# A change to a kernel

A Trainium2 kernel in raw Bass for eight cores. Each change is traced through the code before it is run; then its result is given, and at the end why.

## The inputs

From the reference program:

~~~python
kernel_name = 'mk_seq_postln_d1_jaxref_r8_d8bcbc'
_drawn_inputs = setup_inputs
def setup_inputs(seed: int=0):
    np.random.seed(seed)
    _w = jnp.asarray
    def _L0_attn_setup():
        import jax, jax.numpy as jnp
        import numpy as np
        NUM_HEADS = 16
        key = jax.random.key(seed)
        ks = jax.random.split(key, 5)
        B, S, D = (2, 256, 128)
        q = jax.random.normal(ks[0], (B, S, D), dtype=jnp.float32)
        k = jax.random.normal(ks[1], (B, S, D), dtype=jnp.float32)
        v = jax.random.normal(ks[2], (B, S, D), dtype=jnp.float32)
        in_w = jax.random.normal(ks[3], (3 * D, D), dtype=jnp.float32) * 0.02
        qkv_bias = jnp.zeros((3 * D,), dtype=jnp.float32)
        out_w = jax.random.normal(ks[4], (D, D), dtype=jnp.float32) * 0.02
        out_b = jnp.zeros((D,), dtype=jnp.float32)
        return {'q': q, 'k': k, 'v': v, 'in_w': in_w, 'qkv_bias': qkv_bias, 'out_w': out_w, 'out_b': out_b}
    _L0_attn_in = _L0_attn_setup()
    def _L0_ffn_setup():
        import jax, jax.numpy as jnp
        import numpy as np
        DIM = 128
        HIDDEN = 384
        SCALE = 1.0 / 127.0
        def _dequant(w_int, dtype):
            return w_int.astype(dtype) * jnp.asarray(SCALE, dtype)
        key = jax.random.key(seed)
        k_x, k_g, k_u, k_d = jax.random.split(key, 4)
        x = jax.random.normal(k_x, (4, 256, DIM), dtype=jnp.float32)
        w_gate = jax.random.randint(k_g, (HIDDEN, DIM), -127, 128, dtype=jnp.int32)
        w_up = jax.random.randint(k_u, (HIDDEN, DIM), -127, 128, dtype=jnp.int32)
        w_down = jax.random.randint(k_d, (DIM, HIDDEN), -127, 128, dtype=jnp.int32)
        return {'x': x, 'w_gate': w_gate, 'w_up': w_up, 'w_down': w_down}
    _L0_ffn_in = _L0_ffn_setup()
    _d = {'L0_attn_q': _L0_attn_in['q'], 'L0_attn_k': _L0_attn_in['k'], 'L0_attn_v': _L0_attn_in['v'], 'L0_attn_in_w': _L0_attn_in['in_w'], 'L0_attn_qkv_bias': _L0_attn_in['qkv_bias'], 'L0_attn_out_w': _L0_attn_in['out_w'], 'L0_attn_out_b': _L0_attn_in['out_b'], 'L0_ffn_w_gate': _L0_ffn_in['w_gate'], 'L0_ffn_w_up': _L0_ffn_in['w_up'], 'L0_ffn_w_down': _L0_ffn_in['w_down']}
    _x0 = _d['L0_attn_q']
    _d['L0_attn_q'] = jax.random.normal(jax.random.fold_in(jax.random.key(seed), 1), (8, 512, 128), dtype=_x0.dtype)
    del _x0
    return _d
def setup_inputs(seed=0):
    import zlib
    import numpy as np
    out = dict(_drawn_inputs(seed))
    spreads = {'L0_attn_qkv_bias': (0.0, 0.1), 'L0_attn_out_b': (0.0, 0.1)}
    factors = {'L0_attn_in_w': 8.0}
    for name, (base, spread) in spreads.items():
        noise = np.random.default_rng([zlib.crc32(name.encode()), seed]).standard_normal(out[name].shape)
        drawn = base * np.exp(spread * noise) if base else spread * noise
        out[name] = jnp.asarray(drawn.astype(out[name].dtype))
    for name, factor in factors.items():
        out[name] = (out[name] * factor).astype(out[name].dtype)
    return out
~~~

## The kernel

This version passes the check below. Parts that the changes do not touch are left out, as marked.

~~~python
from contextlib import ExitStack
import numpy as np
import concourse.bass as bass
from concourse import mybir
from concourse.bass_utils import run_bass_kernel_spmd
ALU = mybir.AluOpType
ACT = mybir.ActivationFunctionType
AX = mybir.AxisListType
F32 = mybir.dt.float32
BF16 = mybir.dt.bfloat16
I32 = mybir.dt.int32
NCORES = 8
P = 128
S = 512
D = 128
H = 16
HD = D // H
HID = 384
C = HID // P
J = 4
G = H // J
HALVES = 2
HALF = S // HALVES
NT = HALF // P
KT = S // P
UNITS = HALVES * G
TILES = NT * J
PAIRS = H // 2
SLOTS = 8
SHIFT_SLOT = 6
Q_PART, K_PART = (0, 0, 0, 1, 1, 2), (0, 1, 2, 0, 1, 0)
PARTS = 3
HEAD_ROWS = HD * SLOTS
SHIFT_ROWS = 2 * TILES
OROWS = 32
BANKS = 3
AHEAD = 19
GATE_STEPS = ((UNITS - 2, 7), (UNITS - 1, 0), (UNITS - 1, 1))
TANH_STEPS = ((UNITS - 1, 1), (UNITS - 1, 2), (UNITS - 1, 4))
EPS = 1e-5
WEIGHT_SCALE = 1.0 / 127.0
SCORE_SCALE = 1.0 / float(HD) ** 0.5
TWO_ONES = float(np.uint32(0x3F803F80).view(np.float32))
WQ, WK, BIAS_Q, BIAS_K, LOW, ONES, FIRST = 0, P, 2 * P, 2 * P + 1, 2 * P + 2, 2 * P + 3, 2 * P + 4
WV, WO, V_BIAS, IDENT, O_BIAS, LATER = 0, P, 2 * P, 3 * P, 4 * P, 4 * P + 1
def build_program():
    nc = bass.Bass("TRN2", target_bir_lowering=False)
    first_in = nc.dram_tensor("first_in", [P, FIRST], F32, kind="ExternalInput").ap()
    xT_in = nc.dram_tensor("xT_in", [P, S], F32, kind="ExternalInput").ap()
    later_in = nc.dram_tensor("later_in", [P, LATER], F32, kind="ExternalInput").ap()
    pick_in = nc.dram_tensor("pick_in", [P, 2, 2, PARTS, P], BF16, kind="ExternalInput").ap()
    ffn_in = nc.dram_tensor("ffn_in", [P, 3, HID], I32, kind="ExternalInput").ap()
    out = nc.dram_tensor("out", [S, D], F32, kind="ExternalOutput").ap()
    out_rows = out.rearrange("(h t p) d -> h p t d", h=HALVES, p=P)
    with ExitStack() as ctx:
        def sb(name, shape, dt=F32):
            return ctx.enter_context(nc.sbuf_tensor(name, shape, dt))
        def sem(name):
            return ctx.enter_context(nc.semaphore(name))
        first = sb("first", [P, FIRST])
        xT = sb("xT", [P, S])
        later = sb("later", [P, LATER])
        pick = sb("pick", [P, 2, 2, PARTS, P], BF16)
# ... lines 64 to 67 left out
        q_rest, k_rest = sb("q_rest", [P, S]), sb("k_rest", [P, S])
        q_parts, k_parts = sb("q_parts", [P, SLOTS, S], BF16), sb("k_parts", [P, SLOTS, S], BF16)
        q_stack = sb("q_stack", [P, HALVES, G, 2, HALF], BF16)
# ... lines 71 to 73 left out
        v_rows = sb("v_rows", [P, KT, P])
        v_ones = sb("v_ones", [P, G, KT, J, OROWS])
        neg_max = sb("neg_max", [P, 2, 2, TILES // 2])
        max_twice = sb("max_twice", [P, 2, 2, 2, TILES // 2])
        shift_high = sb("shift_high", [SHIFT_ROWS, P], BF16)
        shift_parts = sb("shift_parts", [SHIFT_ROWS, 2, P], BF16)
        probs = sb("probs", [P, 2, J, S])
        o_raw = sb("o_raw", [P, 2, HALF])
# ... lines 82 to 91 left out
        ps_a = ctx.enter_context(nc.psum_tensor("ps_a", [P, BANKS, S], F32))
        ps_b = ctx.enter_context(nc.psum_tensor("ps_b", [P, BANKS, S], F32))
        ps_o = ctx.enter_context(nc.psum_tensor("ps_o", [P, S], F32))
        ps_m = ctx.enter_context(nc.psum_tensor("ps_m", [P, S], F32))
# ... lines 96 to 100 left out
        q_made, k_made, v_made = sem("q_made"), sem("k_made"), sem("v_made")
        q_first, k_first = sem("q_first"), sem("k_first")
        q_rested, k_rested = sem("q_rested"), sem("k_rested")
        q_second, k_second = sem("q_second"), sem("k_second")
        q_split, k_split = sem("q_split"), sem("k_split")
        q_late_split, q_late_repeated = sem("q_late_split"), sem("q_late_repeated")
        q_repeated, k_repeated = sem("q_repeated"), sem("k_repeated")
# ... lines 108 to 111 left out
        shift_filled = [sem(f"shift_filled{u}") for u in range(UNITS)]
        v_kept, v_filled = sem("v_kept"), sem("v_filled")
        w_scaled, x_bias_added = sem("w_scaled"), sem("x_bias_added")
        a_scored, a_reduced = sem("a_scored"), sem("a_reduced")
        max_repeated, shift_turned, shift_split = sem("max_repeated"), sem("shift_turned"), sem("shift_split")
        b_scored, exp_done, pv_done = sem("b_scored"), sem("exp_done"), sem("pv_done")
        o_kept, o_turned, recip_made, o_rows_made = sem("o_kept"), sem("o_turned"), sem("recip_made"), sem("o_rows_made")
        rows_turned, rows_kept, out_made = sem("rows_turned"), sem("rows_kept"), sem("out_made")
# ... lines 120 to 125 left out
        ident = later[:, IDENT:IDENT + P]
# ... lines 127 to 129 left out
        def place(u):
            return divmod(u, G)
        def head(g, j):
            return (J * g + j) // 2, j % 2
        block = ctx.enter_context(nc.Block())
        @block.sync
        def _(sp):
            sp.dma_start(first[:, :], first_in).then_inc(first_loaded, 16)
# ... lines 138 to 140 left out
            def fill_q(half, p):
                sp.dma_start(q_stack[:, half, p // 2, p % 2, :],
                             q_parts[2 * HD * p:2 * HD * (p + 1), :, HALF * half:HALF * (half + 1)]
                             ).then_inc(q_filled[half][p], 16)
            def fill_k(p):
                sp.dma_start(k_stack[:, p, :], k_parts[2 * HD * p:2 * HD * (p + 1), :, :]).then_inc(k_filled[p], 16)
            def fill_shift(u):
                half, g = place(u)
                sp.wait_ge(shift_split, 2 * u + 2)
                for hh in range(2):
                    row = HEAD_ROWS * hh + SHIFT_SLOT
                    sp.dma_start(q_stack[row:row + 2, half, g, :, :].rearrange("c j s -> c (j s)"),
                                 shift_parts[TILES * hh:TILES * (hh + 1), u % 2, :]).then_inc(shift_filled[u], 16)
            sp.wait_ge(slots_set, 2)
            for p in range(2, PAIRS):
                if p == 2:
# ... lines 157 to 159 left out
                if p == 2:
                    sp.wait_ge(q_repeated, 2)
                    sp.wait_ge(q_split, 1)
                fill_q(0, p)
                if p == 5:
                    fill_shift(0)
            fill_shift(1)
            sp.wait_ge(q_late_repeated, 2)
            sp.wait_ge(q_late_split, 1)
            for g in range(G):
                fill_q(1, 2 * g)
                fill_q(1, 2 * g + 1)
                fill_shift(g + 2)
            fill_shift(2 * G - 2)
            fill_shift(2 * G - 1)
            for half in range(HALVES):
                sp.wait_ge(result_made, half + 1)
                sp.dma_start(out_rows[half], result[:, half, :, :]).then_inc(stored, 16)
            sp.wait_ge(stored, 16 * HALVES)
        @block.tensor
        def _(pe):
            pe.wait_ge(warm_set, 1)
            def keep_warm_in(bank, count):
                for _ in range(count):
                    pe.matmul(bank, warm[:, 0:P], warm[:, :], start=True, stop=True)
# ... lines 185 to 195 left out
            for part, ready in enumerate((k_first, k_second, k_split)):
                pe.wait_ge(ready, 2)
                for p in range(2):
                    last = pe.matmul(ps_a[:, 2 * p, :], pick[:, 1, p, part, :], k_parts[:, part, :],
                                     start=(part == 0), stop=(part == PARTS - 1))
            last.then_inc(k_picked, 1)
            for ready in (q_first, q_second, q_split):
                pe.wait_ge(ready, 1)
            for p in range(2):
                for part in range(PARTS):
                    last = pe.matmul(ps_a[:, 1, cols[p]], pick[:, 0, p, part, :],
                                     q_parts[:, Q_PART.index(part), cols[0]],
                                     start=(part == 0), stop=(part == PARTS - 1))
            last.then_inc(q_picked, 1)
            pe.wait_ge(later_loaded, 16)
            for t in range(KT):
# ... lines 212 to 214 left out
            def score_a(n):
                u, a = divmod(n, TILES)
                (half, g), (t, j) = place(u), divmod(a, J)
                p, hh = head(g, j)
                rows = slice(HEAD_ROWS * hh, HEAD_ROWS * (hh + 1))
                if n < BANKS:
                    pe.wait_ge(k_stacked[p], 1)
                    pe.wait_ge(q_stacked, 1)
                elif u > 0 and t == 0 and j % 2 == 0:
                    pe.wait_ge(q_filled[half][p], 16)
                    if half == 0:
                        pe.wait_ge(k_filled[p], 16)
                if n >= BANKS:
                    pe.wait_ge(a_reduced, n - BANKS + 1)
                pe.matmul(ps_a[:, n % BANKS, :], q_stack[rows, half, g, j // 2, P * t:P * (t + 1)],
                          k_stack[rows, p, :], start=True, stop=True).then_inc(a_scored, 1)
            def score_b(m):
                u, b = divmod(m, TILES)
                (half, g), (kp, j) = place(u), divmod(b, J)
                p, hh = head(g, j)
                rows = slice(HEAD_ROWS * hh, HEAD_ROWS * (hh + 1))
                if b == 0:
                    pe.wait_ge(shift_filled[u], 32)
                if m >= BANKS:
                    pe.wait_ge(exp_done, m - BANKS + 1)
                else:
# ... lines 241 to 246 left out
            def weigh_values(u, kt):
                half, g = place(u)
                kp, i = divmod(kt, 2)
                if i == 0:
                    pe.wait_ge(exp_done, TILES * u + J * (kp + 1))
                if kt == 0:
                    pe.wait_ge(v_filled, g + 1)
                    if u == 0:
                        pe.wait_ge(q_rested, 2)
                    else:
                        pe.wait_ge(o_kept, u)
                for j in range(J):
                    last = pe.matmul(ps_o[OROWS * j:OROWS * (j + 1), 0:HALF], v_ones[:, g, kt, j, :],
                                     probs[:, kp, j, HALF * i:HALF * (i + 1)], start=(kt == 0), stop=(kt == KT - 1))
                if i == 1:
                    last.then_inc(pv_done, 1)
            def turn_shift(u, free):
                pe.wait_ge(max_repeated, u + 1)
                pe.wait_ge(*free)
                pe.transpose(ps_m[0:SHIFT_ROWS, 0:P], max_twice[:, u % 2, :, :, :]
                             .rearrange("p h c n -> p (h c n)"), ident).then_inc(shift_turned, 1)
            def turn_outputs(u, free):
                pe.wait_ge(o_kept, u + 1)
                pe.wait_ge(*free)
                for t in range(NT):
                    last = pe.transpose(ps_m[:, t * P:(t + 1) * P], o_raw[:, u % 2, t * P:(t + 1) * P], ident)
                last.then_inc(o_turned, 1)
            def turn_rows(half, bank, free):
                pe.wait_ge(o_rows_made, G * (half + 1))
                pe.wait_ge(*free)
                for t in range(NT):
                    last = pe.transpose(bank[:, t * P:(t + 1) * P], o_rows[:, half, t, :], ident)
                last.then_inc(rows_turned, 1)
# ... lines 280 to 310 left out
            def down(half, c):
# ... lines 312 to 314 left out
                                     w_ffn[:, 2, c * P:(c + 1) * P], start=False, stop=(c == C - 1))
                if c == C - 1:
                    last.then_inc(down_made, 1)
            for n in range(AHEAD):
                score_a(n)
                if n == TILES + 1:
                    turn_shift(0, (v_kept, 1))
                if n == 0:
                    pe.wait_ge(q_rested, 1)
                if n < AHEAD - 1:
                    keep_warm_in(ps_b[:, BANKS - 1, :], 1 if n else 2)
            for m in range(UNITS * TILES):
                u, s = divmod(m, TILES)
                score_b(m)
                if m + AHEAD < UNITS * TILES:
                    score_a(m + AHEAD)
                if s == 0 and u < UNITS - 1:
                    turn_shift(u + 1, (o_rows_made, u - 1) if u >= 2
                               else (shift_split, 2 * u + 2))
                if s == 2 and u >= 1:
                    for kt in (2, 3):
                        weigh_values(u - 1, kt)
                if (u, s) == (G + 1, 3):
                    turn_rows(0, ps_m, (shift_split, 2 * (u + 2)))
                if s == 5 and u >= 1:
                    turn_outputs(u - 1, (rows_kept, 1) if u == G + 1 else (shift_split, 2 * (u + 2))
                                 if u < UNITS - 1 else (o_rows_made, u - 1))
                if s == 6:
                    for kt in (0, 1):
                        weigh_values(u, kt)
                if (u, s) == (G + 1, 7):
                    residual_in(0, (a_reduced, UNITS * TILES))
                    project_out(0)
                if (u, s) == (G + 2, 5):
# ... lines 349 to 378 left out
        def _(act):
# ... lines 380 to 382 left out
            def first_part(made, n, dst, bank, bias, done):
                act.wait_ge(made, n + 1)
                act.activation(dst, bank[:, 0:HALF], ACT.Identity, bias=bias).then_inc(done, 1)
            def second_part(rested, n, dst, src, done):
                act.wait_ge(rested, n + 1)
                act.copy(dst, src).then_inc(done, 1)
            cols = [slice(HALF * n, HALF * (n + 1)) for n in range(2)]
            bias_q, bias_k = first[:, BIAS_Q:BIAS_Q + 1], first[:, BIAS_K:BIAS_K + 1]
            for n in range(2):
                first_part(k_made, n, k_parts[:, 0, cols[n]], ps_b[:, n, :], bias_k, k_first)
            first_part(q_made, 0, q_parts[:, 0, cols[0]], ps_b[:, 2, :], bias_q, q_first)
            for n in range(2):
                second_part(k_rested, n, k_parts[:, 1, cols[n]], k_rest[:, cols[n]], k_second)
            second_part(q_rested, 0, q_parts[:, 3, cols[0]], q_rest[:, cols[0]], q_second)
            first_part(q_made, 1, q_parts[:, 0, cols[1]], ps_o, bias_q, q_first)
            act.wait_ge(k_picked, 1)
            act.activation(k_stack[:, 0, :], ps_a[:, 0, :], ACT.Identity, bias=first[:, ONES:ONES + 1]
                           ).then_inc(k_stacked[0], 1)
            act.wait_ge(q_picked, 1)
            act.copy(q_stack[:, 0, 0, :, :].rearrange("p j s -> p (j s)"), ps_a[:, 1, :]).then_inc(q_stacked, 1)
            act.wait_ge(v_made, 1)
            act.copy(v_rows[:, :, :].rearrange("p t n -> p (t n)"), ps_m[:, :]).then_inc(v_kept, 1)
            second_part(q_rested, 1, q_parts[:, 3, cols[1]], q_rest[:, cols[1]], q_second)
            act.copy(q_parts[:, 1:3, cols[1]], q_parts[:, 0:1, cols[1]].to_broadcast([P, 2, HALF])
                     ).then_inc(q_late_repeated, 1)
            act.wait_ge(q_second, 2)
            act.copy(q_parts[:, 4, cols[1]], q_parts[:, 3, cols[1]]).then_inc(q_late_repeated, 1)
            act.wait_ge(ffn_loaded, 16)
            for w, scale in enumerate((WEIGHT_SCALE, WEIGHT_SCALE, 0.5 * WEIGHT_SCALE)):
                act.mul(w_ffn[:, w, :], w_int[:, w, :], scale).then_inc(w_scaled, 1)
            def exponential(m):
                u, b = divmod(m, TILES)
                kp, j = divmod(b, J)
                act.wait_ge(b_scored, m + 1)
                if u >= 1:
                    act.wait_ge(pv_done, 2 * (u - 1) + kp + 1)
                act.activation(probs[:, kp, j, :], ps_b[:, m % BANKS, :], ACT.Exp, scale=SCORE_SCALE
                               ).then_inc(exp_done, 1)
            def keep_outputs(u):
                act.wait_ge(pv_done, 2 * u + 2)
                if u >= 2:
                    act.wait_ge(o_turned, u - 1)
                act.copy(o_raw[:, u % 2, :], ps_o[:, 0:HALF]).then_inc(o_kept, 1)
# ... lines 426 to 434 left out
                if half:
                    act.wait_ge(gated_done, c + 1)
                act.activation(tanh[:, c, :], bank[:, 0:HALF], ACT.Tanh, scale=0.5).then_inc(tanh_done, 1)
            for m in range(UNITS * TILES):
                u, s = divmod(m, TILES)
                exponential(m)
                if s == 3 and u >= 1:
                    keep_outputs(u - 1)
                if (u, s) == (G + 1, 3):
                    keep_rows(0, ps_m)
# ... lines 445 to 465 left out
        def _(dve):
            dve.memset(warm[:, :].bitcast(F32), 0.0).then_inc(warm_set, 1)
            for parts, word in ((q_parts, 0.0), (k_parts, TWO_ONES)):
                dve.memset(parts[:, SHIFT_SLOT:SLOTS, :].rearrange("p c s -> p (c s)").bitcast(F32), word
                           ).then_inc(slots_set, 1)
            cols = [slice(HALF * n, HALF * (n + 1)) for n in range(2)]
            bias_q, bias_k = first[:, BIAS_Q:BIAS_Q + 1], first[:, BIAS_K:BIAS_K + 1]
            def rest(part_made, n, rest_of, bank, bias, parts, done):
                dve.wait_ge(part_made, n + 1)
                dve.scalar_tensor_tensor(out=rest_of[:, cols[n]], in0=bank[:, 0:HALF], scalar=bias,
                                         in1=parts[:, 0, cols[n]], op0=ALU.add, op1=ALU.subtract).then_inc(done, 1)
            def third_part(rested, second_made, n, rest_of, second, third, done):
                dve.wait_ge(rested, n + 1)
                dve.wait_ge(second_made, n + 1)
                dve.tensor_tensor(third[:, cols[n]], rest_of[:, cols[n]], second[:, cols[n]], ALU.subtract
                                  ).then_inc(done, 1)
            def repeat(parts, to, part, columns, done):
                dve.tensor_copy(parts[:, to, columns], parts[:, part:part + 1, columns]
                                .to_broadcast(parts[:, to, columns].shape)).then_inc(done, 1)
            for n in range(2):
                rest(k_first, n, k_rest, ps_b[:, n, :], bias_k, k_parts, k_rested)
            rest(q_first, 0, q_rest, ps_b[:, 2, :], bias_q, q_parts, q_rested)
            for n in range(2):
                third_part(k_rested, k_second, n, k_rest, k_parts[:, 1, :], k_parts[:, 2, :], k_split)
            third_part(q_rested, q_second, 0, q_rest, q_parts[:, 3, :], q_parts[:, 5, :], q_split)
            repeat(k_parts, slice(3, 6, 2), 0, slice(0, S), k_repeated)
            repeat(k_parts, slice(4, 5), 1, slice(0, S), k_repeated)
            dve.wait_ge(k_picked, 1)
            dve.tensor_scalar(k_stack[:, 1, :], ps_a[:, 2, :], first[:, ONES:ONES + 1], None, ALU.add
                              ).then_inc(k_stacked[1], 1)
            repeat(q_parts, slice(1, 3), 0, cols[0], q_repeated)
            repeat(q_parts, slice(4, 5), 3, cols[0], q_repeated)
            def maxima(n):
                u, a = divmod(n, TILES)
                t, j = divmod(a, J)
                dve.wait_ge(a_scored, n + 1)
                at = NT * (j // 2) + t
                dve.tensor_reduce(neg_max[:, u % 2, j % 2, at:at + 1], ps_a[:, n % BANKS, :], AX.X, ALU.max,
                                  negate=True).then_inc(a_reduced, 1)
            def repeat_maxima(u):
                dve.wait_ge(a_reduced, TILES * (u + 1))
                if u >= 2:
                    dve.wait_ge(shift_turned, u - 1)
                for c in range(2):
                    last = dve.tensor_copy(max_twice[:, u % 2, :, c, :], neg_max[:, u % 2, :, :])
                last.then_inc(max_repeated, 1)
            def shift_high_part(u):
                dve.wait_ge(shift_turned, u + 1)
                if u >= 2:
                    dve.wait_ge(shift_filled[u - 2], 32)
                turned = ps_m[0:SHIFT_ROWS, 0:P]
                dve.tensor_copy(shift_high[:, :], turned).then_inc(shift_split, 1)
            def shift_low_part(u):
                turned = ps_m[0:SHIFT_ROWS, 0:P]
                dve.wait_ge(shift_split, 2 * u + 1)
                dve.scalar_tensor_tensor(out=shift_parts[:, u % 2, :], in0=shift_high[:, :],
                                         scalar=first[0:SHIFT_ROWS, LOW:LOW + 1], in1=turned,
                                         op0=ALU.mult, op1=ALU.add).then_inc(shift_split, 1)
            def sums_inverse(u):
                dve.wait_ge(o_turned, u + 1)
                turned = ps_m[:, 0:HALF].rearrange("p (t j r) -> p t j r", t=NT, j=J)
                dve.reciprocal(recip[:, u % 2, :, :], turned[:, :, :, HD]).then_inc(recip_made, 1)
# ... lines 528 to 535 left out
            def statistics(half, made, y, norm, stats_done, mv_done):
                stats, mean_var = norm[:2]
                dve.wait_ge(made, half + 1)
                for t in range(NT):
                    dve.bn_stats(stats[:, half, t, :], y[t]).then_inc(stats_done, 1)
                for t in range(NT):
                    dve.wait_ge(stats_done, NT * half + t + 1)
                    last = dve.bn_aggr(mean_var[:, half, t, :], stats[:, half, t, :])
                last.then_inc(mv_done, 1)
# ... lines 545 to 564 left out
            def statistics_1(half):
                statistics(half, out_made, y1[half], norm1, stats1, mv1)
            def statistics_2(half):
                statistics(half, down_made, y2, norm2, stats2, mv2)
            for n in range(AHEAD):
                maxima(n)
                if n == 0:
                    rest(q_first, 1, q_rest, ps_o, bias_q, q_parts, q_rested)
                if n == TILES:
                    repeat_maxima(0)
                if n == TILES + 1:
                    shift_high_part(0)
                    shift_low_part(0)
                if n == 2 * TILES:
                    repeat_maxima(1)
            for m in range(UNITS * TILES):
                u, s = divmod(m, TILES)
                if s == 6 and u >= 1:
                    sums_inverse(u - 1)
                if m + AHEAD < UNITS * TILES:
                    maxima(m + AHEAD)
                if s == 6 and u >= 1:
                    finish_heads(u - 1)
                if s == 0 and u < UNITS - 1:
                    shift_high_part(u + 1)
                if s == 1 and u < UNITS - 1:
                    shift_low_part(u + 1)
                if s == 5 and u + 2 < UNITS:
                    repeat_maxima(u + 2)
                if (u, s) == (G + 1, 7):
                    statistics_1(0)
                if (u, s) == (G + 2, 2):
# ... lines 597 to 616 left out
        def _(pool):
            pool.memset(v_ones[:, :, :, :, :], 1.0).then_inc(ones_set, 1)
            pool.memset(minus_half[:, :], -0.5).then_inc(const_set, 1)
            pool.memset(eps[:, :], EPS).then_inc(const_set, 1)
            pool.wait_ge(q_rested, 2)
            pool.wait_ge(q_second, 2)
            pool.tensor_tensor(q_parts[:, 5, HALF:2 * HALF], q_rest[:, HALF:2 * HALF], q_parts[:, 3, HALF:2 * HALF],
                               ALU.subtract).then_inc(q_late_split, 1)
            pool.wait_ge(later_loaded, 16)
            pool.wait_ge(v_kept, 1)
            pool.wait_ge(ones_set, 1)
            for g in range(G):
                cols = slice(J * HD * g, J * HD * (g + 1))
                bias = later[:, V_BIAS:V_BIAS + P][:, cols].rearrange("p (o j d) -> p o j d", o=1, j=J)
                pool.tensor_tensor(v_ones[:, g, :, :, 0:HD], v_rows[:, :, cols].rearrange("p t (j d) -> p t j d", j=J),
                                   bias.to_broadcast([P, KT, J, HD]), ALU.add).then_inc(v_filled, 1)
            pool.wait_ge(xT_loaded, 16)
            pool.tensor_scalar(xT_biased[:, :], xT[:, :], later[:, O_BIAS:O_BIAS + 1], 1.0, ALU.add, ALU.mult
                               ).then_inc(x_bias_added, 1)
            def inverse_deviation(half, norm, mv_done, var_ready, ready):
                _, mean_var, var_eps, rstd = norm
                pool.wait_ge(mv_done, half + 1)
                pool.tensor_tensor(var_eps[:, half, :], mean_var[:, half, :, 1], eps[:, :], ALU.add
                                   ).then_inc(var_ready, 1)
                pool.wait_ge(var_ready, half + 1)
                pool.tensor_tensor(rstd[:, half, :], var_eps[:, half, :], minus_half[:, :], ALU.pow
                                   ).then_inc(ready, 1)
            pool.wait_ge(const_set, 2)
            inverse_deviation(0, norm1, mv1, var1, rstd1)
            inverse_deviation(0, norm2, mv2, var2, rstd2)
    return nc
def kernel(L0_attn_q, L0_attn_k, L0_attn_v, L0_attn_in_w, L0_attn_qkv_bias, L0_attn_out_w, L0_attn_out_b,
           L0_ffn_w_gate, L0_ffn_w_up, L0_ffn_w_down):
    x = np.asarray(L0_attn_q)
    in_w, qkv_bias = np.asarray(L0_attn_in_w), np.asarray(L0_attn_qkv_bias)
    low = np.zeros((P, 1), np.float32)
    for hh in range(2):
        low[TILES * hh + TILES // 2:TILES * (hh + 1)] = -1.0
    ones = np.zeros((2, HD, SLOTS), np.float32)
    ones[:, :, SHIFT_SLOT:] = 1.0
    pick = np.zeros((H, HD, 2, 2, PARTS, 2, HD, SLOTS), mybir.dt.np(BF16))
    for p in range(2):
        for hh in range(2):
            for d in range(HD):
                for slot in range(SHIFT_SLOT):
                    for w, part in enumerate((Q_PART[slot], K_PART[slot])):
                        pick[2 * p + hh, d, w, p, part, hh, d, slot] = 1.0
    first = np.concatenate([in_w[0:D].T, in_w[D:2 * D].T, qkv_bias[0:D, None], qkv_bias[D:2 * D, None], low,
                            ones.reshape(P, 1)], axis=1)
    later = np.concatenate([
        in_w[2 * D:].T, np.asarray(L0_attn_out_w).T, np.broadcast_to(qkv_bias[2 * D:], (P, D)),
        np.eye(P, dtype=np.float32), np.asarray(L0_attn_out_b)[:, None]], axis=1)
# ... lines 669 to 676 left out
~~~

## The check

Each version is built for the chip and then run in the instruction-level simulator with its race detector on. The run must end, and the outputs must be finite and agree with the reference within bounds. A version can fail by a data race, a semaphore race, a deadlock, NaN or inf, wrong values, a read of memory that it has not written, or a refusal by the build. The simulator fills memory that was never written with NaN and refuses most reads of bytes that still belong to an earlier tile.

## Change 1, to the kernel above

~~~diff
--- before.py
+++ after.py
@@ -27,21 +27,23 @@
 TILES = NT * J
 PAIRS = H // 2
 SLOTS = 8
-SHIFT_SLOT = 6
+SHIFT_SLOTS = 2
 Q_PART, K_PART = (0, 0, 0, 1, 1, 2), (0, 1, 2, 0, 1, 0)
+Q_SLOT, K_SLOT = (2, 5, 7), (2, 3, 4)
 PARTS = 3
 HEAD_ROWS = HD * SLOTS
 SHIFT_ROWS = 2 * TILES
 OROWS = 32
 BANKS = 3
-AHEAD = 19
+LEAD, GROWTH = 12, 4
+DIRECT = 0, UNITS - 1
 GATE_STEPS = ((UNITS - 2, 7), (UNITS - 1, 0), (UNITS - 1, 1))
 TANH_STEPS = ((UNITS - 1, 1), (UNITS - 1, 2), (UNITS - 1, 4))
 EPS = 1e-5
 WEIGHT_SCALE = 1.0 / 127.0
 SCORE_SCALE = 1.0 / float(HD) ** 0.5
 TWO_ONES = float(np.uint32(0x3F803F80).view(np.float32))
-WQ, WK, BIAS_Q, BIAS_K, LOW, ONES, FIRST = 0, P, 2 * P, 2 * P + 1, 2 * P + 2, 2 * P + 3, 2 * P + 4
+WQ, WK, BIAS_Q, BIAS_K, ONES, FIRST = 0, P, 2 * P, 2 * P + 1, 2 * P + 2, 2 * P + 3
 WV, WO, V_BIAS, IDENT, O_BIAS, LATER = 0, P, 2 * P, 3 * P, 4 * P, 4 * P + 1
 def build_program():
     nc = bass.Bass("TRN2", target_bir_lowering=False)
@@ -74,8 +76,9 @@
         v_rows = sb("v_rows", [P, KT, P])
         v_ones = sb("v_ones", [P, G, KT, J, OROWS])
         neg_max = sb("neg_max", [P, 2, 2, TILES // 2])
-        max_twice = sb("max_twice", [P, 2, 2, 2, TILES // 2])
-        shift_high = sb("shift_high", [SHIFT_ROWS, P], BF16)
+        ident_bf = sb("ident_bf", [P, P], BF16)
+        max_parts = sb("max_parts", [P, 2, 2, 2, TILES // 2], BF16)
+        max_spread = sb("max_spread", [P, TILES // 2, P], BF16)
         shift_parts = sb("shift_parts", [SHIFT_ROWS, 2, P], BF16)
         probs = sb("probs", [P, 2, J, S])
         o_raw = sb("o_raw", [P, 2, HALF])
@@ -113,7 +116,8 @@
         v_kept, v_filled = sem("v_kept"), sem("v_filled")
         w_scaled, x_bias_added = sem("w_scaled"), sem("x_bias_added")
         a_scored, a_reduced = sem("a_scored"), sem("a_reduced")
-        max_repeated, shift_turned, shift_split = sem("max_repeated"), sem("shift_turned"), sem("shift_split")
+        max_split, shift_turned, shift_kept = sem("max_split"), sem("shift_turned"), sem("shift_kept")
+        ident_made, spread_set = sem("ident_made"), sem("spread_set")
         b_scored, exp_done, pv_done = sem("b_scored"), sem("exp_done"), sem("pv_done")
         o_kept, o_turned, recip_made, o_rows_made = sem("o_kept"), sem("o_turned"), sem("recip_made"), sem("o_rows_made")
         rows_turned, rows_kept, out_made = sem("rows_turned"), sem("rows_kept"), sem("out_made")
@@ -131,6 +135,8 @@
             return divmod(u, G)
         def head(g, j):
             return (J * g + j) // 2, j % 2
+        def scored_by(m):
+            return min(UNITS * TILES, LEAD + m + min(m, GROWTH))
         block = ctx.enter_context(nc.Block())
         @block.sync
         def _(sp):
@@ -146,10 +152,10 @@
                 sp.dma_start(k_stack[:, p, :], k_parts[2 * HD * p:2 * HD * (p + 1), :, :]).then_inc(k_filled[p], 16)
             def fill_shift(u):
                 half, g = place(u)
-                sp.wait_ge(shift_split, 2 * u + 2)
+                sp.wait_ge(shift_kept, u)
                 for hh in range(2):
-                    row = HEAD_ROWS * hh + SHIFT_SLOT
-                    sp.dma_start(q_stack[row:row + 2, half, g, :, :].rearrange("c j s -> c (j s)"),
+                    row = HEAD_ROWS * hh
+                    sp.dma_start(q_stack[row:row + SHIFT_SLOTS, half, g, :, :].rearrange("c j s -> c (j s)"),
                                  shift_parts[TILES * hh:TILES * (hh + 1), u % 2, :]).then_inc(shift_filled[u], 16)
             sp.wait_ge(slots_set, 2)
             for p in range(2, PAIRS):
@@ -161,8 +167,6 @@
                     sp.wait_ge(q_repeated, 2)
                     sp.wait_ge(q_split, 1)
                 fill_q(0, p)
-                if p == 5:
-                    fill_shift(0)
             fill_shift(1)
             sp.wait_ge(q_late_repeated, 2)
             sp.wait_ge(q_late_split, 1)
@@ -171,7 +175,6 @@
                 fill_q(1, 2 * g + 1)
                 fill_shift(g + 2)
             fill_shift(2 * G - 2)
-            fill_shift(2 * G - 1)
             for half in range(HALVES):
                 sp.wait_ge(result_made, half + 1)
                 sp.dma_start(out_rows[half], result[:, half, :, :]).then_inc(stored, 16)
@@ -196,7 +199,7 @@
             for part, ready in enumerate((k_first, k_second, k_split)):
                 pe.wait_ge(ready, 2)
                 for p in range(2):
-                    last = pe.matmul(ps_a[:, 2 * p, :], pick[:, 1, p, part, :], k_parts[:, part, :],
+                    last = pe.matmul(ps_a[:, 2 * p, :], pick[:, 1, p, part, :], k_parts[:, K_SLOT[part], :],
                                      start=(part == 0), stop=(part == PARTS - 1))
             last.then_inc(k_picked, 1)
             for ready in (q_first, q_second, q_split):
@@ -204,7 +207,7 @@
             for p in range(2):
                 for part in range(PARTS):
                     last = pe.matmul(ps_a[:, 1, cols[p]], pick[:, 0, p, part, :],
-                                     q_parts[:, Q_PART.index(part), cols[0]],
+                                     q_parts[:, Q_SLOT[part], cols[0]],
                                      start=(part == 0), stop=(part == PARTS - 1))
             last.then_inc(q_picked, 1)
             pe.wait_ge(later_loaded, 16)
@@ -234,7 +237,7 @@
                 p, hh = head(g, j)
                 rows = slice(HEAD_ROWS * hh, HEAD_ROWS * (hh + 1))
                 if b == 0:
-                    pe.wait_ge(shift_filled[u], 32)
+                    pe.wait_ge(shift_filled[u], 2 if u in DIRECT else 32)
                 if m >= BANKS:
                     pe.wait_ge(exp_done, m - BANKS + 1)
                 else:
@@ -261,10 +264,16 @@
                 if i == 1:
                     last.then_inc(pv_done, 1)
             def turn_shift(u, free):
-                pe.wait_ge(max_repeated, u + 1)
+                pe.wait_ge(max_split, 2 * u + 2)
                 pe.wait_ge(*free)
-                pe.transpose(ps_m[0:SHIFT_ROWS, 0:P], max_twice[:, u % 2, :, :, :]
-                             .rearrange("p h c n -> p (h c n)"), ident).then_inc(shift_turned, 1)
+                if u in DIRECT:
+                    for n in range(TILES // 2):
+                        last = pe.matmul(ps_m[:, P * n:P * (n + 1)], max_spread[:, n, :], ident_bf[:, :],
+                                         start=True, stop=True)
+                else:
+                    last = pe.matmul(ps_m[0:SHIFT_ROWS, 0:P], max_parts[:, u % 2, :, :, :]
+                                     .rearrange("p h c n -> p (h c n)"), ident_bf[:, :], start=True, stop=True)
+                last.then_inc(shift_turned, 1)
             def turn_outputs(u, free):
                 pe.wait_ge(o_kept, u + 1)
                 pe.wait_ge(*free)
@@ -315,33 +324,32 @@
                                      w_ffn[:, 2, c * P:(c + 1) * P], start=False, stop=(c == C - 1))
                 if c == C - 1:
                     last.then_inc(down_made, 1)
-            for n in range(AHEAD):
+            for n in range(LEAD):
                 score_a(n)
-                if n == TILES + 1:
-                    turn_shift(0, (v_kept, 1))
                 if n == 0:
                     pe.wait_ge(q_rested, 1)
-                if n < AHEAD - 1:
+                if n < LEAD - 1:
                     keep_warm_in(ps_b[:, BANKS - 1, :], 1 if n else 2)
+            pe.wait_ge(ident_made, 1)
+            turn_shift(0, (v_kept, 1))
             for m in range(UNITS * TILES):
                 u, s = divmod(m, TILES)
                 score_b(m)
-                if m + AHEAD < UNITS * TILES:
-                    score_a(m + AHEAD)
-                if s == 0 and u < UNITS - 1:
-                    turn_shift(u + 1, (o_rows_made, u - 1) if u >= 2
-                               else (shift_split, 2 * u + 2))
+                for n in range(scored_by(m), scored_by(m + 1)):
+                    score_a(n)
                 if s == 2 and u >= 1:
                     for kt in (2, 3):
                         weigh_values(u - 1, kt)
+                if s == 2 and u < UNITS - 1:
+                    turn_shift(u + 1, (o_rows_made, u - 1) if u >= 2 else (shift_kept, 1) if u else (shift_filled[0], 2))
                 if (u, s) == (G + 1, 3):
-                    turn_rows(0, ps_m, (shift_split, 2 * (u + 2)))
-                if s == 5 and u >= 1:
-                    turn_outputs(u - 1, (rows_kept, 1) if u == G + 1 else (shift_split, 2 * (u + 2))
-                                 if u < UNITS - 1 else (o_rows_made, u - 1))
+                    turn_rows(0, ps_m, (shift_kept, u + 1))
                 if s == 6:
                     for kt in (0, 1):
                         weigh_values(u, kt)
+                if s == 6 and u >= 1:
+                    turn_outputs(u - 1, (rows_kept, 1) if u == G + 1 else (shift_kept, u + 1)
+                                 if u < G + 1 else (shift_filled[UNITS - 1], 2) if u == G + 2 else (o_rows_made, u - 1))
                 if (u, s) == (G + 1, 7):
                     residual_in(0, (a_reduced, UNITS * TILES))
                     project_out(0)
@@ -389,12 +397,12 @@
             cols = [slice(HALF * n, HALF * (n + 1)) for n in range(2)]
             bias_q, bias_k = first[:, BIAS_Q:BIAS_Q + 1], first[:, BIAS_K:BIAS_K + 1]
             for n in range(2):
-                first_part(k_made, n, k_parts[:, 0, cols[n]], ps_b[:, n, :], bias_k, k_first)
-            first_part(q_made, 0, q_parts[:, 0, cols[0]], ps_b[:, 2, :], bias_q, q_first)
+                first_part(k_made, n, k_parts[:, K_SLOT[0], cols[n]], ps_b[:, n, :], bias_k, k_first)
+            first_part(q_made, 0, q_parts[:, Q_SLOT[0], cols[0]], ps_b[:, 2, :], bias_q, q_first)
             for n in range(2):
-                second_part(k_rested, n, k_parts[:, 1, cols[n]], k_rest[:, cols[n]], k_second)
-            second_part(q_rested, 0, q_parts[:, 3, cols[0]], q_rest[:, cols[0]], q_second)
-            first_part(q_made, 1, q_parts[:, 0, cols[1]], ps_o, bias_q, q_first)
+                second_part(k_rested, n, k_parts[:, K_SLOT[1], cols[n]], k_rest[:, cols[n]], k_second)
+            second_part(q_rested, 0, q_parts[:, Q_SLOT[1], cols[0]], q_rest[:, cols[0]], q_second)
+            first_part(q_made, 1, q_parts[:, Q_SLOT[0], cols[1]], ps_o, bias_q, q_first)
             act.wait_ge(k_picked, 1)
             act.activation(k_stack[:, 0, :], ps_a[:, 0, :], ACT.Identity, bias=first[:, ONES:ONES + 1]
                            ).then_inc(k_stacked[0], 1)
@@ -402,11 +410,11 @@
             act.copy(q_stack[:, 0, 0, :, :].rearrange("p j s -> p (j s)"), ps_a[:, 1, :]).then_inc(q_stacked, 1)
             act.wait_ge(v_made, 1)
             act.copy(v_rows[:, :, :].rearrange("p t n -> p (t n)"), ps_m[:, :]).then_inc(v_kept, 1)
-            second_part(q_rested, 1, q_parts[:, 3, cols[1]], q_rest[:, cols[1]], q_second)
-            act.copy(q_parts[:, 1:3, cols[1]], q_parts[:, 0:1, cols[1]].to_broadcast([P, 2, HALF])
+            second_part(q_rested, 1, q_parts[:, Q_SLOT[1], cols[1]], q_rest[:, cols[1]], q_second)
+            act.copy(q_parts[:, 3:5, cols[1]], q_parts[:, 2:3, cols[1]].to_broadcast([P, 2, HALF])
                      ).then_inc(q_late_repeated, 1)
             act.wait_ge(q_second, 2)
-            act.copy(q_parts[:, 4, cols[1]], q_parts[:, 3, cols[1]]).then_inc(q_late_repeated, 1)
+            act.copy(q_parts[:, 6, cols[1]], q_parts[:, 5, cols[1]]).then_inc(q_late_repeated, 1)
             act.wait_ge(ffn_loaded, 16)
             for w, scale in enumerate((WEIGHT_SCALE, WEIGHT_SCALE, 0.5 * WEIGHT_SCALE)):
                 act.mul(w_ffn[:, w, :], w_int[:, w, :], scale).then_inc(w_scaled, 1)
@@ -418,6 +426,12 @@
                     act.wait_ge(pv_done, 2 * (u - 1) + kp + 1)
                 act.activation(probs[:, kp, j, :], ps_b[:, m % BANKS, :], ACT.Exp, scale=SCORE_SCALE
                                ).then_inc(exp_done, 1)
+            def keep_shift_rows(u, hh):
+                half, g = place(u)
+                row = HEAD_ROWS * hh
+                act.wait_ge(shift_turned, u + 1)
+                act.copy(q_stack[row:row + SHIFT_SLOTS, half, g, :, :].rearrange("c j s -> c (j s)"),
+                         ps_m[row:row + SHIFT_SLOTS, :]).then_inc(shift_filled[u], 1)
             def keep_outputs(u):
                 act.wait_ge(pv_done, 2 * u + 2)
                 if u >= 2:
@@ -435,9 +449,13 @@
                 if half:
                     act.wait_ge(gated_done, c + 1)
                 act.activation(tanh[:, c, :], bank[:, 0:HALF], ACT.Tanh, scale=0.5).then_inc(tanh_done, 1)
+            keep_shift_rows(0, 0)
+            keep_shift_rows(0, 1)
             for m in range(UNITS * TILES):
                 u, s = divmod(m, TILES)
                 exponential(m)
+                if (u, s) == (UNITS - 2, 3):
+                    keep_shift_rows(UNITS - 1, 0)
                 if s == 3 and u >= 1:
                     keep_outputs(u - 1)
                 if (u, s) == (G + 1, 3):
@@ -466,14 +484,14 @@
         def _(dve):
             dve.memset(warm[:, :].bitcast(F32), 0.0).then_inc(warm_set, 1)
             for parts, word in ((q_parts, 0.0), (k_parts, TWO_ONES)):
-                dve.memset(parts[:, SHIFT_SLOT:SLOTS, :].rearrange("p c s -> p (c s)").bitcast(F32), word
+                dve.memset(parts[:, 0:SHIFT_SLOTS, :].rearrange("p c s -> p (c s)").bitcast(F32), word
                            ).then_inc(slots_set, 1)
             cols = [slice(HALF * n, HALF * (n + 1)) for n in range(2)]
             bias_q, bias_k = first[:, BIAS_Q:BIAS_Q + 1], first[:, BIAS_K:BIAS_K + 1]
             def rest(part_made, n, rest_of, bank, bias, parts, done):
                 dve.wait_ge(part_made, n + 1)
                 dve.scalar_tensor_tensor(out=rest_of[:, cols[n]], in0=bank[:, 0:HALF], scalar=bias,
-                                         in1=parts[:, 0, cols[n]], op0=ALU.add, op1=ALU.subtract).then_inc(done, 1)
+                                         in1=parts[:, 2, cols[n]], op0=ALU.add, op1=ALU.subtract).then_inc(done, 1)
             def third_part(rested, second_made, n, rest_of, second, third, done):
                 dve.wait_ge(rested, n + 1)
                 dve.wait_ge(second_made, n + 1)
@@ -486,15 +504,15 @@
                 rest(k_first, n, k_rest, ps_b[:, n, :], bias_k, k_parts, k_rested)
             rest(q_first, 0, q_rest, ps_b[:, 2, :], bias_q, q_parts, q_rested)
             for n in range(2):
-                third_part(k_rested, k_second, n, k_rest, k_parts[:, 1, :], k_parts[:, 2, :], k_split)
-            third_part(q_rested, q_second, 0, q_rest, q_parts[:, 3, :], q_parts[:, 5, :], q_split)
-            repeat(k_parts, slice(3, 6, 2), 0, slice(0, S), k_repeated)
-            repeat(k_parts, slice(4, 5), 1, slice(0, S), k_repeated)
+                third_part(k_rested, k_second, n, k_rest, k_parts[:, K_SLOT[1], :], k_parts[:, K_SLOT[2], :], k_split)
+            third_part(q_rested, q_second, 0, q_rest, q_parts[:, Q_SLOT[1], :], q_parts[:, Q_SLOT[2], :], q_split)
+            repeat(k_parts, slice(5, 8, 2), 2, slice(0, S), k_repeated)
+            repeat(k_parts, slice(6, 7), 3, slice(0, S), k_repeated)
             dve.wait_ge(k_picked, 1)
             dve.tensor_scalar(k_stack[:, 1, :], ps_a[:, 2, :], first[:, ONES:ONES + 1], None, ALU.add
                               ).then_inc(k_stacked[1], 1)
-            repeat(q_parts, slice(1, 3), 0, cols[0], q_repeated)
-            repeat(q_parts, slice(4, 5), 3, cols[0], q_repeated)
+            repeat(q_parts, slice(3, 5), 2, cols[0], q_repeated)
+            repeat(q_parts, slice(6, 7), 5, cols[0], q_repeated)
             def maxima(n):
                 u, a = divmod(n, TILES)
                 t, j = divmod(a, J)
@@ -502,25 +520,17 @@
                 at = NT * (j // 2) + t
                 dve.tensor_reduce(neg_max[:, u % 2, j % 2, at:at + 1], ps_a[:, n % BANKS, :], AX.X, ALU.max,
                                   negate=True).then_inc(a_reduced, 1)
-            def repeat_maxima(u):
-                dve.wait_ge(a_reduced, TILES * (u + 1))
-                if u >= 2:
-                    dve.wait_ge(shift_turned, u - 1)
-                for c in range(2):
-                    last = dve.tensor_copy(max_twice[:, u % 2, :, c, :], neg_max[:, u % 2, :, :])
-                last.then_inc(max_repeated, 1)
-            def shift_high_part(u):
+            def keep_shift(u):
                 dve.wait_ge(shift_turned, u + 1)
-                if u >= 2:
+                if u >= 3:
                     dve.wait_ge(shift_filled[u - 2], 32)
-                turned = ps_m[0:SHIFT_ROWS, 0:P]
-                dve.tensor_copy(shift_high[:, :], turned).then_inc(shift_split, 1)
-            def shift_low_part(u):
-                turned = ps_m[0:SHIFT_ROWS, 0:P]
-                dve.wait_ge(shift_split, 2 * u + 1)
-                dve.scalar_tensor_tensor(out=shift_parts[:, u % 2, :], in0=shift_high[:, :],
-                                         scalar=first[0:SHIFT_ROWS, LOW:LOW + 1], in1=turned,
-                                         op0=ALU.mult, op1=ALU.add).then_inc(shift_split, 1)
+                dve.tensor_copy(shift_parts[:, u % 2, :], ps_m[0:SHIFT_ROWS, 0:P]).then_inc(shift_kept, 1)
+            def keep_shift_rows(u, hh):
+                half, g = place(u)
+                row = HEAD_ROWS * hh
+                dve.wait_ge(shift_turned, u + 1)
+                dve.tensor_copy(q_stack[row:row + SHIFT_SLOTS, half, g, :, :].rearrange("c j s -> c (j s)"),
+                                ps_m[row:row + SHIFT_SLOTS, :]).then_inc(shift_filled[u], 1)
             def sums_inverse(u):
                 dve.wait_ge(o_turned, u + 1)
                 turned = ps_m[:, 0:HALF].rearrange("p (t j r) -> p t j r", t=NT, j=J)
@@ -566,31 +576,21 @@
                 statistics(half, out_made, y1[half], norm1, stats1, mv1)
             def statistics_2(half):
                 statistics(half, down_made, y2, norm2, stats2, mv2)
-            for n in range(AHEAD):
+            for n in range(LEAD):
                 maxima(n)
                 if n == 0:
                     rest(q_first, 1, q_rest, ps_o, bias_q, q_parts, q_rested)
-                if n == TILES:
-                    repeat_maxima(0)
-                if n == TILES + 1:
-                    shift_high_part(0)
-                    shift_low_part(0)
-                if n == 2 * TILES:
-                    repeat_maxima(1)
             for m in range(UNITS * TILES):
                 u, s = divmod(m, TILES)
-                if s == 6 and u >= 1:
+                for n in range(scored_by(m), scored_by(m + 1)):
+                    maxima(n)
+                if s == 7 and u >= 1:
                     sums_inverse(u - 1)
-                if m + AHEAD < UNITS * TILES:
-                    maxima(m + AHEAD)
-                if s == 6 and u >= 1:
                     finish_heads(u - 1)
-                if s == 0 and u < UNITS - 1:
-                    shift_high_part(u + 1)
-                if s == 1 and u < UNITS - 1:
-                    shift_low_part(u + 1)
-                if s == 5 and u + 2 < UNITS:
-                    repeat_maxima(u + 2)
+                if s == 3 and u < UNITS - 2:
+                    keep_shift(u + 1)
+                if s == 3 and u == UNITS - 2:
+                    keep_shift_rows(UNITS - 1, 1)
                 if (u, s) == (G + 1, 7):
                     statistics_1(0)
                 if (u, s) == (G + 2, 2):
@@ -618,11 +618,13 @@
             pool.memset(v_ones[:, :, :, :, :], 1.0).then_inc(ones_set, 1)
             pool.memset(minus_half[:, :], -0.5).then_inc(const_set, 1)
             pool.memset(eps[:, :], EPS).then_inc(const_set, 1)
+            pool.memset(max_spread[:, :, :].rearrange("p n r -> p (n r)").bitcast(F32), 0.0).then_inc(spread_set, 1)
             pool.wait_ge(q_rested, 2)
             pool.wait_ge(q_second, 2)
-            pool.tensor_tensor(q_parts[:, 5, HALF:2 * HALF], q_rest[:, HALF:2 * HALF], q_parts[:, 3, HALF:2 * HALF],
+            pool.tensor_tensor(q_parts[:, Q_SLOT[2], HALF:2 * HALF], q_rest[:, HALF:2 * HALF], q_parts[:, Q_SLOT[1], HALF:2 * HALF],
                                ALU.subtract).then_inc(q_late_split, 1)
             pool.wait_ge(later_loaded, 16)
+            pool.tensor_copy(ident_bf[:, :], ident).then_inc(ident_made, 1)
             pool.wait_ge(v_kept, 1)
             pool.wait_ge(ones_set, 1)
             for g in range(G):
@@ -633,6 +635,18 @@
             pool.wait_ge(xT_loaded, 16)
             pool.tensor_scalar(xT_biased[:, :], xT[:, :], later[:, O_BIAS:O_BIAS + 1], 1.0, ALU.add, ALU.mult
                                ).then_inc(x_bias_added, 1)
+            def split_maxima(u):
+                if u in DIRECT:
+                    spread = max_spread[:, :, :].rearrange("p n (h r) -> p h n r", h=2)
+                    high, low = spread[:, :, :, 0], spread[:, :, :, 1]
+                else:
+                    high, low = max_parts[:, u % 2, :, 0, :], max_parts[:, u % 2, :, 1, :]
+                pool.wait_ge(a_reduced, TILES * (u + 1))
+                if u >= 2:
+                    pool.wait_ge(shift_turned, u - 1)
+                pool.tensor_copy(high, neg_max[:, u % 2, :, :]).then_inc(max_split, 1)
+                pool.wait_ge(max_split, 2 * u + 1)
+                pool.tensor_tensor(low, neg_max[:, u % 2, :, :], high, ALU.subtract).then_inc(max_split, 1)
             def inverse_deviation(half, norm, mv_done, var_ready, ready):
                 _, mean_var, var_eps, rstd = norm
                 pool.wait_ge(mv_done, half + 1)
@@ -642,6 +656,9 @@
                 pool.tensor_tensor(rstd[:, half, :], var_eps[:, half, :], minus_half[:, :], ALU.pow
                                    ).then_inc(ready, 1)
             pool.wait_ge(const_set, 2)
+            pool.wait_ge(spread_set, 1)
+            for u in range(UNITS):
+                split_maxima(u)
             inverse_deviation(0, norm1, mv1, var1, rstd1)
             inverse_deviation(0, norm2, mv2, var2, rstd2)
     return nc
@@ -649,19 +666,16 @@
            L0_ffn_w_gate, L0_ffn_w_up, L0_ffn_w_down):
     x = np.asarray(L0_attn_q)
     in_w, qkv_bias = np.asarray(L0_attn_in_w), np.asarray(L0_attn_qkv_bias)
-    low = np.zeros((P, 1), np.float32)
-    for hh in range(2):
-        low[TILES * hh + TILES // 2:TILES * (hh + 1)] = -1.0
     ones = np.zeros((2, HD, SLOTS), np.float32)
-    ones[:, :, SHIFT_SLOT:] = 1.0
+    ones[:, :, 0:SHIFT_SLOTS] = 1.0
     pick = np.zeros((H, HD, 2, 2, PARTS, 2, HD, SLOTS), mybir.dt.np(BF16))
     for p in range(2):
         for hh in range(2):
             for d in range(HD):
-                for slot in range(SHIFT_SLOT):
+                for slot in range(SLOTS - SHIFT_SLOTS):
                     for w, part in enumerate((Q_PART[slot], K_PART[slot])):
-                        pick[2 * p + hh, d, w, p, part, hh, d, slot] = 1.0
-    first = np.concatenate([in_w[0:D].T, in_w[D:2 * D].T, qkv_bias[0:D, None], qkv_bias[D:2 * D, None], low,
+                        pick[2 * p + hh, d, w, p, part, hh, d, SHIFT_SLOTS + slot] = 1.0
+    first = np.concatenate([in_w[0:D].T, in_w[D:2 * D].T, qkv_bias[0:D, None], qkv_bias[D:2 * D, None],
                             ones.reshape(P, 1)], axis=1)
     later = np.concatenate([
         in_w[2 * D:].T, np.asarray(L0_attn_out_w).T, np.broadcast_to(qkv_bias[2 * D:], (P, D)),
~~~

### Trace

1. The diff in order.
- Constants: shift slots move from 6,7 to 0,1. `Q_SLOT`, `K_SLOT` and `LEAD, GROWTH = 12, 4` are new, `DIRECT = (0, 7)`, `LOW` goes and `FIRST = 2P+3`.
- Buffers: `max_twice` and `shift_high` go. `ident_bf`, `max_parts` and `max_spread` come, all bf16.
- Semaphores: `max_split`, `shift_kept`, `ident_made` and `spread_set` replace `max_repeated` and `shift_split`.
- SP: `fill_shift(0)` and `fill_shift(7)` go; the others wait `shift_kept >= u`.
- PE: slot indices, `turn_shift` as bf16 matmuls, new look-ahead, `turn_outputs` moved to s=6.
- ACT: slot indices and `keep_shift_rows` for unit 0 (both) and unit 7 (hh=0).
- DVE: `keep_shift`, `keep_shift_rows(7, 1)`, `sums_inverse`/`finish_heads` at s=7.
- Pool: memset, `ident_bf`, `split_maxima`.
- Host: `pick`, `ones` and `first` follow.

2. Slots. Q: first part in slot 2, copied to 3:5; second in 5, copied to 6; third in 7. That gives parts 0,0,0,1,1,2 for slots 2..7. K: slots 2,3,4 hold parts 0,1,2; `slice(5, 8, 2)` repeats part 0 into 5 and 7, and 6 takes slot 3, giving 0,1,2,0,1,0. Both equal `Q_PART` and `K_PART`. `rest` reads slot 2, where `first_part` writes for both. `pick[..., SHIFT_SLOTS + slot]` agrees, and the ones bias is set on slots 0:2. The memset covers slots 0:2, zeros for q and ones for k. `first` has 128+128+1+1+1 = 259 columns = 2P+3.

3. Same-engine reads on ACT: the copy of slot 2 to 3:5 on `cols[1]` follows the wait `q_rested >= 2`, which DVE can only reach after `q_first` 2. The copy of slot 5 waits `q_second` 2. Both are ordered.

4. Is the direct layout right? `max_spread` viewed as p h n r puts high at column 64h and low at 64h+1 of block n. The matmul against the identity yields `ps_m[64h + c, 128n + p]`. The destination is `q_stack[64h:64h+2, half, g]` flattened over (j, s), index 256(j//2)+128t+p, and `at = 2(j//2)+t` is that n. Start partitions are 0 and 64. The narrow write goes to SBUF, and PSUM takes fp32 matmul output. High is bf16 and low is the rounded remainder, so the identity product is exact, with the old precision. Four `start=True` matmuls share one bank, but they clear bits, not data, and nothing accumulates.

5. DMA layout for units 1..6: `max_parts` rows are 8h+4c+n. `shift_parts[8hh:8hh+8]` maps to two rows of 512, c outer and n inner, as the destination requires. Shapes are [16,128] on both sides of `keep_shift`.

6. Look-ahead by hand. `scored_by`: 12 at m=0, 14 at 1, 16 at 2, 18 at 3, 20 at 4, then 16+m. m=47 issues tile 63. PE and DVE use the same ranges, so no tile is skipped or doubled. `turn_shift(1)` at m=2 needs 16 maxima; 18 are scored by then. For u=3, m=26, 43 are scored and 40 needed. The last, `turn_shift(7)` at m=50, needs 64, all done at 47.

7. `neg_max` is now read by Pool and overwritten by DVE two units later. Does anything order this? `maxima(16)` waits `a_scored >= 17`; PE issues that tile at m=2, after `turn_shift(0)` waited `max_split >= 2`. For slot 1, tile 24 is issued at m=8 and `turn_shift(1)` waited for 4 at m=2. In general tile 8(u+3) comes after m=8u+2. The PE wait therefore closes the write-after-read.

8. Pool's own chain: high, `wait_ge(max_split, 2*u+1)`, low. Rewriting `max_parts[:, u%2]` waits `shift_turned >= u-1`, i.e. turn u-2 done. `max_spread` is read at turn 0 and rewritten at unit 7 after `shift_turned >= 6`. Its zeros are ordered by `spread_set`. `ident_bf` waits `later_loaded`, and PE waits `ident_made`. Consecutive Pool instructions are no barrier between cores, but every one here works partition by partition, and the dependent ones have waits.

9. `ps_m` users in PE order. v, released by `v_kept`; turn 0, released by `shift_filled[0]` 2; turn 1 by `shift_kept` 1 before turn 2. In u=1, outputs 0 wait `shift_kept` 2, which is the copy of turn 2. In u=2, turn 3 waits `o_rows_made` 1, reached at DVE (1,7). In u=5: turn 6 waits `o_rows_made` 4, rows wait `shift_kept` 6, outputs 4 wait `rows_kept` 1. In u=6: turn 7 waits `o_rows_made` 5, outputs 5 wait `shift_filled[7]` 2. In u=7: outputs 6 wait `o_rows_made` 6. Each release names the last reader.

10. At (6,3) ACT reads `ps_m[0:2]` and DVE `ps_m[64:66]` possibly together. Is that a bank conflict? The Trainium skill's PSUM page keeps engines apart per bank and 32-partition quadrant, and reports different quadrants of one bank running clean. These are quadrants 0 and 2, with different SBUF rows written. How exactly the detector draws this line is a residual risk.

11. `q_stack` shift rows: unit 0 rows are written by ACT after `shift_turned` 1, which lies behind all unit-0 scores. Unit 7 rows likewise follow `q_filled[1][6..7]`, awaited by PE before those scores. DMA fills 1..6 wait `shift_kept >= u`, the same chain. `shift_parts` reuse from u=3 waits `shift_filled[u-2]` 32.

12. Deadlock? PE stops at `ident_made`; Pool needs `q_second` 2, which ACT issues before `keep_shift_rows(0, ·)`, after `v_made`, which PE has passed. Score 8..11 need pairs 2 and 3, filled by SP ahead of `fill_shift(1)`. `fill_shift(1)` needs DVE m=3; `fill_shift(4)` m=27, then `fill_q` for unit 7, first used at m=40. `keep_outputs(u-1)` needs `o_turned` u-1, issued at PE (u-1,6). Pool reaches `inverse_deviation` after split 7, which needs DVE m=47 maxima, issued before `statistics_1(0)`. No cycle in printed lines.

13. `finish_heads` now follows `sums_inverse` directly. Its body is left out. At (6,6) and (7,6) the old code also had no maxima between them, since 54+19 exceeds 64, so the new adjacency already occurred there. The hidden bodies of `project_out`, `keep_rows` and the late blocks are not judged; the moved s=6/7 steps could interact with them.

14. `shift_filled[7]` gets one increment each from ACT and DVE and the waits ask for the full 2, so no subset can meet them. `shift_filled[0]` gets two from ACT.

15. Weighing: no fault follows from the printed lines. The riskiest new access is Pool's read of `neg_max` against DVE's later maxima, closed by `pe.wait_ge(max_split, 2 * u + 2)` ahead of the later scores. Next is the two-engine read of `ps_m`, closed by quadrants. The forecast is that the version should pass.

Verdict before the run: it passes the check (chance of passing: 83 in 100).

### Result

The version passed the check.

## Why change 1 passed

A near version deadlocked:

~~~text
DeadlockException: Deadlock detected!
simulate(): machine quiescent with 5 timeline(s) still parked — deadlock:
  Core 0: PE waits for DVE, DVE waits for PE.
  Core 0: PE is stuck at I-217 (EventSemaphore, just before kernel.py:274): shift_kept (Sem169) is 0 and must be >= 1. DVE I-1175 (TensorCopy, kernel.py:527) would add 1, but comes 5 instructions after I-1170, where DVE is stuck; 5 more instructions would add to it.
  Core 0: DVE is stuck at I-1170 (EventSemaphore, just before kernel.py:521): a_scored (Sem165) is 18 and must be >= 19. PE I-225 (Matmult, kernel.py:232) would add 1, but comes 8 instructions after I-217, where PE is stuck; 45 more instructions would add to it.
[cut]
~~~

From that version to this one:

~~~diff
--- before.py
+++ after.py
@@ -153,5 +153,5 @@
             def fill_shift(u):
                 half, g = place(u)
-                sp.wait_ge(shift_kept, u + 1)
+                sp.wait_ge(shift_kept, u)
                 for hh in range(2):
                     row = HEAD_ROWS * hh
@@ -342,13 +342,13 @@
                         weigh_values(u - 1, kt)
                 if s == 2 and u < UNITS - 1:
-                    turn_shift(u + 1, (o_rows_made, u - 1) if u >= 2 else (shift_kept, u + 1))
+                    turn_shift(u + 1, (o_rows_made, u - 1) if u >= 2 else (shift_kept, 1) if u else (shift_filled[0], 2))
                 if (u, s) == (G + 1, 3):
-                    turn_rows(0, ps_m, (shift_kept, u + 2))
+                    turn_rows(0, ps_m, (shift_kept, u + 1))
                 if s == 6:
                     for kt in (0, 1):
                         weigh_values(u, kt)
                 if s == 6 and u >= 1:
-                    turn_outputs(u - 1, (rows_kept, 1) if u == G + 1 else (shift_kept, u + 2)
-                                 if u < UNITS - 1 else (shift_filled[u], 2))
+                    turn_outputs(u - 1, (rows_kept, 1) if u == G + 1 else (shift_kept, u + 1)
+                                 if u < G + 1 else (shift_filled[UNITS - 1], 2) if u == G + 2 else (o_rows_made, u - 1))
                 if (u, s) == (G + 1, 7):
                     residual_in(0, (a_reduced, UNITS * TILES))
~~~

The place most likely to break is the renumbering of `shift_kept`. Units 0 and 7 are `DIRECT` and never raise it. Only `keep_shift` for units 1 to 6 does, so unit u's copy brings the count to u, and 6 is the final value.

The near version waited as if unit 0 also counted. At m=2 its `turn_shift(1)` waited for `(shift_kept, 1)`, which only `keep_shift(1)` supplies. That copy itself waits for `shift_turned` 2, the increment of this very turn. On DVE it also stands behind `maxima(18)`. The message shows the cycle: PE sees `shift_kept` at 0 and needs 1. DVE sees `a_scored` at 18 and needs 19, because PE issues tile 18 only at m=3.

The passing line gives `(shift_filled[0], 2)` when u is 0. Those two increments are ACT's copies of the unit 0 rows out of `ps_m`, issued before its first exponential. They are the last readers of the bank and depend on nothing later on PE.

The other edited waits on `shift_kept` follow the same count. In the last two units `turn_outputs` waits for `shift_filled[7]` 2 (u = 6) and `o_rows_made` 6 (u = 7) instead. In the near version `fill_shift(6)` and `turn_rows` would both need 7, above the total of 6 (not run). The rule comes from the code and the message.

On a chip. No chip run of this version is shown, and a pass in the simulator leaves that open.

The trace in hindsight. Steps 9 and 12 decided it: step 9 names "turn 0, released by `shift_filled[0]` 2" and the later `shift_kept` values, and step 12 looks for a cycle. Those counts recompute correctly.

Step 12 is false where it says "`keep_outputs(u-1)` needs `o_turned` u-1, issued at PE (u-1,6)". That call waits for `o_turned` u-2, raised by `turn_outputs(u-3)` at PE (u-2,6). The true wait is one unit looser, so the conclusion stands.

The pass settles step 10's doubt about the simulator's detector: ACT and DVE reading different quadrants of `ps_m` was accepted. Step 13 rested on left-out bodies; the pass covers them in the simulator.

To carry over. When some units stop incrementing a shared counting semaphore, recount its value after each remaining increment and its final total. Then check that each wait's increment does not depend on the instruction behind that wait.
